# A change to a kernel

A Trainium2 kernel in raw Bass. Each change is traced through the code before it is run; then its result is given, and at the end why.

## The inputs

From the reference program:

~~~python
kernel_name = 'mk_gps_d1_gnn_r8_0d0820'
~~~

The reference program's inputs, by name, type and shape:

~~~text
x: float32 [1250, 512]
src: int32 [40000]
dst: int32 [40000]
L0_gnn_W1: float32 [512, 1024]
L0_gnn_b1: float32 [1024]
L0_gnn_W2: float32 [1024, 512]
L0_gnn_b2: float32 [512]
L0_gnn_eps: float32 [1]
L0_mix_W_qkv: float32 [1536, 512]
L0_mix_W_out: float32 [512, 512]
L0_mix_b_out: float32 [512]
L0_ffn_router_w: float32 [16, 512]
L0_ffn_router_b: float32 [16]
L0_ffn_w1: float32 [16, 256, 512]
L0_ffn_b1: float32 [16, 256]
L0_ffn_w2: float32 [16, 512, 256]
L0_ffn_b2: float32 [16, 512]
~~~

## The kernel

This version passes the check below. Parts that the changes do not touch are left out, as marked.

~~~python
from contextlib import ExitStack
import concourse.bass as bass
from concourse import mybir
P = 128
N = 1250
D = 512
NT = 10
LAST = N - (NT - 1) * P
KD = D // P
HEADS, DH = 8, 64
PAIRS = HEADS // 2
BLOCKS = [(0, 418), (418, 416), (834, 416)]
BW = 418
FC_TILES = [range(0, 3), range(3, 6), range(6, 8), range(8, 10)]
LN_GROUPS = NT // 2
NEEDS = [-(-(o + n) // P) for o, n in BLOCKS]
HID = 1024
KH = HID // P
EDGES = 40000
CE = 125
CP = 80
CJ = 4
NC = CP * CJ
WD = 16
NW = NT * P // WD
WPG = P // WD
WCOL = NT * WD
RING = 2
WBUF = 8
OHW = P + WCOL
RW = max(-(-EDGES * WD // (N * CE)) + 1, 1) * OHW
USUAL = [-(-EDGES * max(0, min(WD, N - w * WD)) // (N * CE)) + 1 for w in range(NW)]
FIRST = [sum(USUAL[:w]) for w in range(NW + 1)]
HALVES = [sorted({0, n // 2}) for n in USUAL]
BEFORE = [sum(len(h) for h in HALVES[:w]) for w in range(NW + 1)]
EXP = 16
DFF = 256
KF = DFF // P
EW = KD * DFF + KF * D
MAXT = 2 * N // P + EXP + 5
EPS = 1e-5
SCALE = DH ** -0.5
CAP = NT * P
XS_ROWS = EXP * CAP + 6 * P
FILLS = [range(i * (XS_ROWS // P) // HEADS * P, (i + 1) * (XS_ROWS // P) // HEADS * P) for i in range(HEADS)]
FAR_DOWN = -3.0e38
WHOLE = 12582912.0
FAR = 1000.0
def layer(nc, x, src, dst, wqkv, wo, bo, gw1, gb1, gw2, gb2, geps, rw, rb, ew, eb1, eb2, out):
    f32r = mybir.dt.float32r
    f32, f16, bf16, i32 = mybir.dt.float32, mybir.dt.float16, mybir.dt.bfloat16, mybir.dt.int32
    ALU = mybir.AluOpType
    ACT = mybir.ActivationFunctionType
    X = mybir.AxisListType.X
    xn_rows = nc.dram_tensor("xn_rows", [NT * P, D], f32, kind="Internal").ap()
    xs = nc.dram_tensor("slots", [XS_ROWS, D], f32, kind="Internal").ap()
    with ExitStack() as ctx:
        def sb(name, shape, dt=f32):
            return ctx.enter_context(nc.sbuf_tensor(name, shape, dt))
        def sem(name):
            return ctx.enter_context(nc.semaphore(name))
        SLAB = 198848
        SLAB_AT = -(-nc.sbuf_base // 32) * 32
        arena = sb("arena", [P, SLAB // 4])
        def at(a, shape, parts=P):
            n = 1
            for s in shape:
                n *= s
            v = arena[0:parts, a // 4:a // 4 + n]
            if len(shape) == 2:
                v = v.rearrange("p (a b) -> p a b", b=shape[1])
            if len(shape) == 3:
                v = v.rearrange("p (a b c) -> p a b c", b=shape[1], c=shape[2])
            return v
        def split_tensor(name, a, shape):
            return nc.alloc_sbuf_tensor_at(name, [P] + shape, f32r, offset=SLAB_AT + a, align_bytes=8)
        A_T, RINGB, VALB = 0, 10240, 24576
        XN, RSTT, SET0 = 27216, 47696, 68176
        SETB = 3 * 4 * N + 120
        TMPK = SET0 + SETB
        SET1 = 88416
        NPB = 2
        RSTB = RINGB + 7680
        SPAREB = RSTB + 4 * D
        QT, KT, VT = 117408, 137408, 157888
        XR = VT + 4 * NT * D
        K32, Q32, VAT = SET0, VT, SET1 + 8192
        PROBS = SET0 + 4 * PAIRS * N
# ... lines 89 to 100 left out
        NCP = NC + max(USUAL)
# ... lines 102 to 126 left out
        w1, w2 = at(W1RAW, [KD, HID]), at(W2RAW, [KH, D])
        w2_lo = split_tensor("w2_lo", W2RAW, [KH, D])
        w2_hi = split_tensor("w2_hi", VT, [KH, D])
        HB = 3 * P
        h_hi = split_tensor("h_hi", HHI, [KH, HB])
        h_lo = split_tensor("h_lo", HHI + 4 * KH * HB, [KH, HB])
        h_32 = at(HHI + 4 * KH * HB, [KH, HB])
        xr = at(VT + NT * D * 4, [NT, D])
        x2n_t = at(VT + NT * D * 4 - 4096, [2, KD, P])
        x2n = at(XN, [NT, D])
        E_BASE = 16384 // 4
        def expert_at(e):
            return E_BASE + (EXP - 1 - e) * EW
        S = 4 * (E_BASE + EXP * EW)
        xg = at(S, [2, D])
        xg_t = at(S + 4096, [2, KD, P])
        hg_t = at(S + 8192, [2, KF, P])
        y_sb = at(S + 10240, [2, D])
        yg = at(0, [2, NT, D])
        def small(k, *shape):
            return at(640 * k, list(shape))
        logits, prob, tmp, oh1, oh2, rank, gates = (small(k, NT, EXP) for k in range(7))
        red, red2, red3, top_e, sums_red, sums_red2 = (at(4480 + 40 * k, [NT]) for k in range(6))
        total, ntile, tstart, tend, skip = (at(4736 + 64 * k, [EXP]) for k in range(5))
        tef, tsum = at(5120, [MAXT]), at(5280, [MAXT])
        many = at(5440, [EXP, NT])
        cum = at(6080, [EXP, EXP])
        tcmp = at(7104, [MAXT, EXP])
        tskip = at(9664, [MAXT, EXP])
        gates_t = at(S + 14336, [NT * P], parts=EXP)
        w1_now = at(S + 19456, [2, KD * DFF])
        ident = sb("ident", [P, P])
        spare_col = sb("spare_col", [CE, 2, 1])
        spare_f = sb("spare_f", [CE, 4])
        spare_i = sb("spare_i", [CE, 1], i32)
        bias_b2, bias_bo = sb("bias_b2", [P, D]), sb("bias_bo", [P, D])
        iota16 = sb("iota16", [P, WCOL], f16)
# ... lines 164 to 172 left out
        minrow = sb("minrow", [1, 2 * NW])
        bounds = sb("bounds", [1, NW, 2], i32)
        extras = sb("extras", [1, NW // 2], i32)
        valid = sb("valid", [P, NT])
        einv = sb("einv", [P, EXP])
        thr = sb("thr", [P, NT])
        tidx = sb("tidx", [P, MAXT])
        below = sb("below", [P, EXP, EXP])
        eps_c = sb("eps_c", [P, 1])
        eps1 = sb("eps1", [P, 1])
        b1 = sb("b1", [P, KH])
        rw_sb = sb("rw_sb", [P, KD, EXP])
        rb_sb = sb("rb_sb", [P, EXP])
        b2_sb = sb("b2_sb", [EXP, D])
        eb1_sb = sb("eb1_sb", [P, EXP * KF])
        ebase = sb("ebase", [P, EXP])
        seen = sb("seen", [P, EXP], bf16)
        seen_f = sb("seen_f", [P, EXP])
        tbase = sb("tbase", [P, MAXT], i32)
        stats = sb("stats", [P, NT, 6])
        mv = sb("mv", [P, NT, 2])
        std = sb("std", [P, NT])
        rstd = sb("rstd", [P, NT])
        gate = sb("gate", [P, 2, NT])
        slot = sb("slot", [P, 2, NT], i32)
        te = sb("te", [P, MAXT], i32)
        lies_at = sb("lies_at", [P, MAXT], i32)
        npair = sb("npair", [P, 1], i32)
        bank = [ctx.enter_context(nc.psum_tensor(f"bank{i}", [P, 512], f32)) for i in range(8)]
        AV, AW, NB = 4, (5, 7), 6
        def window_at(w):
            return bank[AW[w // 2 % 2]][:, w % 2 * WCOL:w % 2 * WCOL + WCOL]
        x_in = [sem(f"x_in{i}") for i in range(LN_GROUPS)]
        edges_in, bias_in, b1_in, rw_in, rb_in, b2_in, eps_in = (
# ... lines 207 to 213 left out
        dve_chain, var_ready, std_ready, xn_ready = (sem(s) for s in ("dve_chain", "var_ready", "std_ready", "xn_ready"))
# ... lines 215 to 231 left out
        out_ps, out_added = sem("out_ps"), sem("out_added")
        w2_hi_ready, w2_lo_ready = sem("w2_hi_ready"), sem("w2_lo_ready")
        wo_hi_ready, wo_lo_ready, o_hi_ready = (sem(n) for n in ("wo_hi_ready", "wo_lo_ready", "o_hi_ready"))
        w1_hi_ready, w1_lo_ready, rst_hi_ready, rst_lo_ready = (
            sem(n) for n in ("w1_hi_ready", "w1_lo_ready", "rst_hi_ready", "rst_lo_ready"))
        hid_ps, hid_hi, hid_lo = sem("hid_ps"), sem("hid_hi"), sem("hid_lo")
        mix_ps, x2_ready = sem("mix_ps"), sem("x2_ready")
        var2_ready, std2_ready, x2n_ready, x2nt_ps, x2nt_saved, logit_ps = (
            sem(s) for s in ("var2_ready", "std2_ready", "x2n_ready", "x2nt_ps", "x2nt_saved", "logit_ps"))
        shifted_ready, exp_ready, mask_ready, rank_ps, slots_ready, route_ready = (
            sem(s) for s in ("shifted_ready", "exp_ready", "mask_ready", "rank_ps", "slots_ready", "route_ready"))
        gates_ready, gt_ps, gt_saved, gb_ps, gb_added = (
            sem(s) for s in ("gates_ready", "gt_ps", "gt_saved", "gb_ps", "gb_added"))
# ... lines 245 to 256 left out
        def rows(t):
            return LAST if t == NT - 1 else P
# ... lines 259 to 262 left out
        NPROJ = len(projections)
        steps = [(p, b, t) for p in range(PAIRS) for b in range(len(BLOCKS)) for t in range(NT)]
        NS = len(steps)
        NM = PAIRS * len(BLOCKS)
        NPRE = NPROJ + NT
        HIGH_FROM = 8
        PREP, FROM, EARLY = 4, 8, 16
        EVERY = 1.675
        pe_after, act_after, dve_after = ([[] for _ in range(NPRE + NS)] for _ in range(3))
        def start(w):
            return FROM + w * (NPRE - FROM) / EARLY if w < EARLY else NPRE + (w - EARLY) * EVERY
        summed = []
        def used(made):
            return made + (2 if made >= NPRE - 1 else 1)
# ... lines 277 to 297 left out
        def _(sp):
            xv = x[0:(NT - 1) * P, :].rearrange("(t p) d -> p t d", p=P)
            def tiles_of_x(i, landed):
                sp.dma_start(xr[:, 2 * i:min(2 * i + 2, NT - 1), :],
                             xv[:, 2 * i:min(2 * i + 2, NT - 1), :]).then_inc(landed, 16)
            def columns_of_w(i, landed):
                sp.dma_start(w_qkv[:, (i + 1) % 3, :, :], wqkv[:, :, i * D:(i + 1) * D]).then_inc(landed, 16)
# ... lines 305 to 319 left out
            for i, fill in enumerate(FILLS):
                sp.wait_ge(qk_ps, 1 + i * NS // len(FILLS))
                sp.dma_start(xs[fill.start:fill.stop, :].rearrange("(t p) d -> p t d", p=P),
                             zeros.unsqueeze(1).to_broadcast([P, len(fill) // P, D])).then_inc(zero_filled, 16)
                if i == 5:
                    sp.dma_start(w_o[:, :, :], wo).then_inc(wo_in, 16)
            def expert(e):
                sp.dma_start(arena[:, expert_at(e):expert_at(e) + EW], ew[e]).then_inc(ew_in[e], 16)
            def rows_of(i):
                return xs[bass.ds(sp.value_load(tbase[0:1, bass.ds(i, 1)], min_val=0, max_val=XS_ROWS - P), P), :]
# ... lines 330 to 338 left out
            sp.dma_start(w2[:, :, :], gw2).then_inc(w2_in, 16)
            sp.wait_ge(hid_ps, KH * len(FC_TILES))
            for e in (0, 9, 10, 11, EXP - 1):
                expert(e)
# ... lines 343 to 364 left out
        def _(pool):
            count = [0]
            def link(ins):
                count[0] += 1
                ins.then_inc(pool_chain, 1)
                pool.wait_ge(pool_chain, count[0])
# ... lines 371 to 396 left out
            link(pool.memset(ones[:, :], 1.0))
            def ramp(t, pattern, base=0, per_partition=0):
                link(pool.iota(t, pattern=pattern, base=base, channel_multiplier=per_partition,
                               allow_small_or_imprecise_dtypes=True))
            ramp(iota16[:, :], [[1, WCOL]])
            ramp(win_idx[:, :], [[1, NW]])
            ramp(chunk_idx[:, :], [[1, CJ]], 0, CJ)
            ramp(chunk_neg[:, :], [[-1, CJ]], 0, -CJ)
            ramp(einv[:, :], [[-1, EXP]], EXP)
            ramp(thr[:, :], [[P, NT]])
            ramp(tidx[:, :], [[1, MAXT]])
            ramp(ebase[:, :], [[CAP, EXP]])
            pool.sem_inc(consts_ready, 1)
            pool.wait_ge(bias_in, 32)
            link(pool.tensor_tensor(bias_b2[:, :], bias_b2[:, :], bias_bo[:, :], ALU.add))
            pool.sem_inc(bias_ready, 1)
            pool.wait_ge(edge_ps, 1)
            link(pool.memset(zeros, 0.0))
            pool.sem_inc(zeros_ready, 1)
            def split_pair(p):
                pool.wait_ge(proj_saved, 6 * (p + 1))
                for hi, lo, of, ready in ((k_hi, k_lo, k_t, k_split), (q_hi, q_lo, q_t, q_split)):
                    link(pool.tensor_copy(hi[p][:, :], of[:, p, :]))
                    link(pool.tensor_tensor(lo[p][:, :], of[:, p, :], hi[p][:, :].bitcast(f32), ALU.subtract))
                    pool.sem_inc(ready, 1)
            def window_columns(w):
                if w == 0:
                    pool.wait_ge(chunks_ready, 1)
                if w >= WBUF:
                    pool.wait_ge(onehots_ready, BEFORE[w - WBUF + 1])
                n = USUAL[w]
                lo = pool.value_load(bounds[0:1, w, 0:1], min_val=0, max_val=NC - 1)
                to = window_cols[:, w % WBUF, :, 0:n]
                link(pool.tensor_copy(to, edge_cols[:, :, bass.ds(lo, n)]))
                link(pool.tensor_scalar(to[:, 0, :], to[:, 0, :], float(-WCOL * w), None, ALU.add))
                pool.sem_inc(cols_ready, 1)
# ... lines 433 to 435 left out
            def link_spare(ins):
                ins.then_inc(spare_chain, 1)
                pool.reg_add(links, links, 1)
                pool.wait_ge(spare_chain, pool.snap(links, min_val=1, max_val=16 * NW * NC))
                pool.sem_inc(spare_waited, 1)
            def spare_chunks(w):
                both = pool.value_load(extras[0:1, w // 2:w // 2 + 1], min_val=0, max_val=2 * NC)
                with pool.If(both > 0):
                    pool.wait_ge(xn_stored, 16)
                    for v in (w, w + 1):
                        spare_window(v)
            def spare_window(w):
                extra = pool.value_load(bounds[0:1, w, 1:2], min_val=0, max_val=NC)
                with pool.If(extra > 0):
# ... lines 450 to 452 left out
                    with pool.Fori(0, extra):
                        pool.wait_ge(spare_used, pool.snap(pairs, min_val=0, max_val=NW * NC) + 1)
                        pool.sem_inc(spare_waited, 1)
                        link_spare(pool.tensor_copy(
                            spare_col[:, :, :], edge_cols[:, :, bass.ds(pool.snap(chunk, min_val=0, max_val=NC - 1), 1)]))
# ... lines 458 to 469 left out
                        pool.indirect_dma_start(
                            out=spare_rows, out_offset=None, in_=xn_rows,
                            in_offset=bass.IndirectOffsetOnAxis(ap=spare_i[:, :], axis=0)).then_inc(spare_in, 16)
                        pool.tensor_scalar(spare_to, iota16[0:CE, 0:P], to, None, ALU.is_equal).then_inc(spare_ready, 1)
                        pool.reg_add(pairs, pairs, 1)
                        pool.reg_add(chunk, chunk, 1)
                    pool.wait_ge(spare_ready, pool.snap(pairs, min_val=1, max_val=NW * NC))
                    pool.sem_inc(spare_waited, 1)
            for _, what, i in sorted([(start(max(w - 4, 0)), "cols", w) for w in range(NW)]
                                     + [(6 * (p + 1) + 0.5, "split", p) for p in range(PAIRS)]
# ... lines 480 to 484 left out
            for t in (8, 9) + tuple(range(8)):
                r = rows(t)
                pool.wait_ge(base_in[t // 2], 48 if t // 2 == LN_GROUPS - 1 else 32)
                pool.tensor_tensor(xr[0:r, t, :], xr[0:r, t, :], xn[0:r, t, :], ALU.add).then_inc(base_ready, 1)
            pool.wait_ge(zero_filled, 16 * HEADS)
            for t in range(NT):
                pool.wait_ge(slots_ready, 1 + sum(1 for tiles in FC_TILES if tiles[-1] < t))
                for k in range(2):
                    pool.indirect_dma_start(
                        out=xs, out_offset=bass.IndirectOffsetOnAxis(ap=slot[0:rows(t), k, t:t + 1], axis=0),
                        in_=x2n[0:rows(t), t, :], in_offset=None).then_inc(scattered, 16)
            pool.wait_ge(xg_in[1], 16)
            pool.wait_ge(mix_ps, NT)
            late = [3, 4, 5, 6, 7, 8, 12, 13, 14]
            def load_next():
                e = late.pop(0)
                pool.dma_start(arena[:, expert_at(e):expert_at(e) + EW], ew[e]).then_inc(ew_in[e], 16)
            load_next()
            load_next()
# ... lines 504 to 521 left out
        def _(act):
            copy = ACT.Copy
            def deviation(i):
                act.wait_ge(var_ready, i + 1)
                act.activation(std[:, 2 * i:2 * i + 2], std[:, 2 * i:2 * i + 2], ACT.Sqrt).then_inc(std_ready, 1)
            def save_turned(t):
                act.wait_ge(xnt_ps, t + 1)
                act.activation(xn_t[:, :, t * P:(t + 1) * P],
                               bank[6 + t % 2][:, :].rearrange("p (k n) -> p k n", k=KD),
                               copy).then_inc(xnt_saved, 1)
# ... lines 532 to 569 left out
            def save_attention(m):
                p, b = m // len(BLOCKS), m % len(BLOCKS)
                o, n = BLOCKS[b]
                act.wait_ge(av_step, NT * (m + 1))
                act.activation(o_hi[p][:, o:o + n], bank[AV][:, 0:n], copy).then_inc(o_hi_ready, 1)
# ... lines 575 to 603 left out
            def exponents(f):
                tt = slice(FC_TILES[f][0], FC_TILES[f][-1] + 1)
                act.wait_ge(shifted_ready, f + 1)
                act.activation(prob[:, tt, :], logits[:, tt, :], ACT.Exp).then_inc(exp_ready, 1)
# ... lines 608 to 611 left out
            for f, tiles in enumerate(FC_TILES):
                n = min(N, tiles[-1] * P + P) - tiles[0] * P
                if tiles[0]:
                    act.wait_ge(mix_ps, tiles[0])
                for m in range(KH):
                    if tiles[0] == 0:
                        act.activation(w2_hi[:, m, :], w2[:, m, :], copy).then_inc(w2_hi_ready, 1)
                    act.wait_ge(hid_ps, g + 1)
                    act.activation(h_32[:, m, 0:n], bank[g % 4][:, 0:n], ACT.Relu, bias=b1[:, m:m + 1])
                    act.activation(h_hi[:, m, 0:n], bank[g % 4][:, 0:n], ACT.Relu,
                                   bias=b1[:, m:m + 1]).then_inc(hid_hi, 1)
                    g += 1
                    if tiles[0] and m == 5:
                        exponents(f - 1)
                for t in tiles:
                    act.wait_ge(var2_ready, t + 1)
                    act.activation(std[:, t:t + 1], std[:, t:t + 1], ACT.Sqrt).then_inc(std2_ready, 1)
                    act.wait_ge(x2nt_ps, t + 1)
                    if t >= 2:
                        act.wait_ge(logit_ps, t - 1)
                    act.activation(x2n_t[:, t % 2, :, :], bank[6][:, :].rearrange("p (k n) -> p k n", k=KD),
                                   copy).then_inc(x2nt_saved, 1)
            act.wait_ge(mix_ps, NT)
            for e in range(1, 3):
                act.dma_start(arena[:, expert_at(e):expert_at(e) + EW], ew[e]).then_inc(ew_in[e], 16)
            exponents(len(FC_TILES) - 1)
            for tiles in FC_TILES[:-1]:
# ... lines 639 to 664 left out
        def _(dve):
            count = [0]
            def link(ins):
                count[0] += 1
                ins.then_inc(dve_chain, 1)
                dve.wait_ge(dve_chain, count[0])
            def spread(i):
                dve.wait_ge(x_in[i], 32 if i == LN_GROUPS - 1 else 16)
                if i == LN_GROUPS - 1:
                    dve.wait_ge(xpad_ready, 1)
                for t in (2 * i, 2 * i + 1):
                    ins = dve.bn_stats(stats[:, t, :], xr[:, t, :])
                link(ins)
                for t in (2 * i, 2 * i + 1):
                    ins = dve.bn_aggr(mv[:, t, :], stats[:, t, :])
                link(ins)
                dve.tensor_scalar_add(std[:, 2 * i:2 * i + 2], mv[:, 2 * i:2 * i + 2, 1], EPS).then_inc(var_ready, 1)
            spread(0)
            for i in range(LN_GROUPS):
# ... lines 684 to 687 left out
                for t in (2 * i, 2 * i + 1):
                    dve.tensor_scalar(xn[:, t, :], xr[:, t, :], mv[:, t, 0:1], rstd[:, t:t + 1],
                                      ALU.subtract, ALU.mult).then_inc(xn_ready, 1)
            dve.wait_ge(edges_in, 32)
            dve.wait_ge(consts_ready, 2)
# ... lines 693 to 702 left out
            dve.scalar_tensor_tensor(out=val_f, in0=val_f, scalar=float(WD), in1=off_i,
                                     op0=ALU.mult, op1=ALU.add).then_inc(edge_ready, 1)
            for jj in range(CJ):
                dve.tensor_scalar(marks[:, 0, :, jj], win_idx[:, :], last5[:, jj:jj + 1], FAR, ALU.is_gt, ALU.mult)
# ... lines 707 to 713 left out
            link(last)
            dve.tensor_reduce(marks2, marks.rearrange("p a w j -> p (a w) j"), X, ALU.min).then_inc(marks_ready, 1)
            dve.wait_ge(mins_ps, 1)
            dve.tensor_reduce(mincol[:, :], bank[AW[0]][0:NW, 0:2 * CP].rearrange("w (a p) -> w a p", a=2), X,
                              ALU.min).then_inc(mincol_ready, 1)
            dve.wait_ge(min_ps, 1)
            link(dve.tensor_copy(minrow[:, :], bank[NB][0:1, 0:2 * NW]))
# ... lines 721 to 746 left out
            def do(what, i, half=0):
                if what == "window":
# ... lines 749 to 752 left out
                    if i >= RING:
                        dve.wait_ge(onehots_used, FIRST[i - RING] + min(k0 + n, USUAL[i - RING]))
                    hot = ring[:, i % RING * RW + k0 * OHW:i % RING * RW + (k0 + n) * OHW].rearrange(
                        "p (k c) -> p k c", c=OHW)
# ... lines 757 to 763 left out
                else:
# ... lines 765 to 769 left out
                    dve.scalar_tensor_tensor(out=rst, in0=xn_lo[i][:, :].bitcast(f32), scalar=eps1[:, 0:1],
                                             in1=rst, op0=ALU.mult, op1=ALU.add).then_inc(rst_ready, 1)
            for turn in range(FROM, NPRE):
                if HIGH_FROM < turn <= HIGH_FROM + NT:
# ... lines 774 to 781 left out
            def keep_rest(m):
                p, (o, n) = m // len(BLOCKS), BLOCKS[m % len(BLOCKS)]
                dve.wait_ge(o_hi_ready, m + 1)
                dve.tensor_tensor(o_lo[p][:, o:o + n], bank[AV][:, 0:n], o_hi[p][:, o:o + n].bitcast(f32),
                                  ALU.subtract).then_inc(av_saved, 1)
# ... lines 787 to 808 left out
            def add_out(t):
                r = rows(t)
                dve.wait_ge(base_ready, min(t + 3, NT))
                dve.wait_ge(bias_ready, 1)
                link(dve.tensor_tensor(xr[0:r, t, :], xr[0:r, t, :], bias_b2[0:r, :], ALU.add))
                dve.wait_ge(out_ps, t + 1)
                dve.tensor_tensor(xr[0:r, t, :], xr[0:r, t, :], bank[(5 + t) % 8][0:r, :], ALU.add).then_inc(out_added, 1)
# ... lines 816 to 825 left out
            def over_e(a, n):
                return a.unsqueeze(2).to_broadcast([P, n, EXP])
            def over_t(a, n):
                return a.unsqueeze(1).to_broadcast([P, n, EXP])
            def pick(f):
                tiles = FC_TILES[f]
                n, tt = len(tiles), slice(tiles[0], tiles[-1] + 1)
                lg, best, second = logits[:, tt, :], oh1[:, tt, :], oh2[:, tt, :]
                work, top, inv = tmp[:, tt, :], red[:, tt], over_t(einv[:, :], n)
                dve.wait_ge(logit_ps, tiles[-1] + 1)
                dve.wait_ge(rb_in, 16)
                lg_ps = bank[7][:, tiles[0] * EXP:(tiles[-1] + 1) * EXP].rearrange("p (t e) -> p t e", e=EXP)
                link(dve.tensor_tensor(lg, lg_ps, over_t(rb_sb[:, :], n), ALU.add))
                link(dve.tensor_reduce(top, lg, X, ALU.max))
                link(dve.tensor_tensor(lg, lg, over_e(top, n), ALU.subtract))
                dve.sem_inc(shifted_ready, 1)
                link(dve.scalar_tensor_tensor(out=work, in0=lg, scalar=0.0, in1=inv, op0=ALU.is_equal, op1=ALU.mult))
                link(dve.tensor_reduce(top, work, X, ALU.max))
                link(dve.tensor_tensor(best, inv, over_e(top, n), ALU.is_equal))
                link(dve.scalar_tensor_tensor(out=work, in0=best, scalar=FAR_DOWN, in1=lg, op0=ALU.mult, op1=ALU.add))
                link(dve.tensor_reduce(top, work, X, ALU.max))
                link(dve.tensor_tensor(work, work, over_e(top, n), ALU.is_equal))
                link(dve.tensor_tensor(work, work, inv, ALU.mult))
                link(dve.tensor_reduce(top, work, X, ALU.max))
                link(dve.tensor_tensor(second, inv, over_e(top, n), ALU.is_equal))
                mask_v = mask16[:, tiles[0] * EXP:(tiles[-1] + 1) * EXP].rearrange("p (t e) -> p t e", e=EXP)
                link(dve.tensor_tensor(mask_v, best, second, ALU.add))
                if tiles[-1] == NT - 1:
                    link(dve.tensor_scalar(mask_v[:, n - 1, :], mask_v[:, n - 1, :], valid[:, NT - 1:NT], None, ALU.mult))
                dve.sem_inc(mask_ready, 1)
            def place(f):
                tiles = FC_TILES[f]
                n, tt = len(tiles), slice(tiles[0], tiles[-1] + 1)
                at_rank = NT * EXP
                rank_v = bank[7][:, at_rank + tiles[0] * EXP:at_rank + (tiles[-1] + 1) * EXP].rearrange(
                    "p (t e) -> p t e", e=EXP)
                dve.wait_ge(rank_ps, f + 1)
                link(dve.tensor_tensor(rank[:, tt, :], rank_v, over_t(ebase[:, :], n), ALU.add))
                dve.tensor_tensor(tmp[:, tt, :], oh1[:, tt, :], rank[:, tt, :], ALU.mult)
                link(dve.tensor_tensor(gates[:, tt, :], oh2[:, tt, :], rank[:, tt, :], ALU.mult))
                dve.tensor_reduce(sums_red[:, tt], tmp[:, tt, :], X, ALU.add)
                link(dve.tensor_reduce(sums_red2[:, tt], gates[:, tt, :], X, ALU.add))
                dve.tensor_copy(slot[:, 0, tt], sums_red[:, tt])
                link(dve.tensor_copy(slot[:, 1, tt], sums_red2[:, tt]))
                dve.sem_inc(slots_ready, 1)
            def tally(f):
                tiles = FC_TILES[f]
                mask_v = mask16[:, tiles[0] * EXP:(tiles[-1] + 1) * EXP].rearrange("p (t e) -> p e t", e=EXP)
                link(dve.tensor_reduce(total, mask_v, X, ALU.add))
                link(dve.tensor_tensor(seen_f[:, :], seen_f[:, :], total, ALU.add))
                link(dve.tensor_copy(seen[:, :], seen_f[:, :]))
            def weigh(f):
                tiles = FC_TILES[f]
                n, tt = len(tiles), slice(tiles[0], tiles[-1] + 1)
                pr = prob[:, tt, :]
                dve.wait_ge(exp_ready, f + 1)
                link(dve.tensor_reduce(red2[:, tt], pr, X, ALU.add))
                link(dve.reciprocal(red3[:, tt], red2[:, tt]))
                link(dve.tensor_tensor(pr, pr, over_e(red3[:, tt], n), ALU.mult))
                dve.tensor_reduce(gate[:, 0, tt], pr, X, ALU.max)
                link(dve.tensor_tensor(tmp[:, tt, :], pr, oh2[:, tt, :], ALU.mult))
                dve.tensor_reduce(gate[:, 1, tt], tmp[:, tt, :], X, ALU.add)
                mask_v = mask16[:, tiles[0] * EXP:(tiles[-1] + 1) * EXP].rearrange("p (t e) -> p t e", e=EXP)
                link(dve.tensor_tensor(gates[:, tt, :], pr, mask_v, ALU.mult))
                dve.sem_inc(gates_ready, 1)
            dve.wait_ge(out_added, NT)
            g = 0
            for f, tiles in enumerate(FC_TILES):
                n = min(N, tiles[-1] * P + P) - tiles[0] * P
                for m in range(KH):
                    if tiles[0] == 0:
                        dve.wait_ge(w2_hi_ready, m + 1)
                        dve.scalar_tensor_tensor(out=w2_lo[:, m, :], in0=w2[:, m, :], scalar=1.0, in1=w2_hi[:, m, :].bitcast(f32),
                                                 op0=ALU.mult, op1=ALU.subtract).then_inc(w2_lo_ready, 1)
                    dve.wait_ge(hid_hi, g + 1)
                    dve.tensor_tensor(h_lo[:, m, 0:n], h_32[:, m, 0:n], h_hi[:, m, 0:n].bitcast(f32),
                                      ALU.subtract).then_inc(hid_lo, 1)
                    g += 1
                    if f and m == 4:
                        pick(f - 1)
                    if f and m == 7:
                        place(f - 1)
                        tally(f - 1)
                        weigh(f - 1)
                for t in tiles:
                    r = rows(t)
                    dve.wait_ge(mix_ps, t + 1)
                    link(dve.tensor_tensor(xr[0:r, t, :], xr[0:r, t, :], bank[4 + t % 2][0:r, :], ALU.add))
                    dve.sem_inc(x2_ready, 1)
                    link(dve.bn_stats(stats[:, t, :], xr[:, t, :]))
                    link(dve.bn_aggr(mv[:, t, :], stats[:, t, :]))
# ... lines 917 to 919 left out
                    dve.tensor_scalar(x2n[:, t, :], xr[:, t, :], mv[:, t, 0:1], rstd[:, t:t + 1],
                                      ALU.subtract, ALU.mult).then_inc(x2n_ready, 1)
            pick(len(FC_TILES) - 1)
            place(len(FC_TILES) - 1)
            link(dve.tensor_copy(total, bank[7][:, 2 * NT * EXP:2 * NT * EXP + EXP]))
            link(dve.tensor_tensor(many, total.unsqueeze(2).to_broadcast([P, EXP, NT]),
                                   thr[:, :].unsqueeze(1).to_broadcast([P, EXP, NT]), ALU.is_gt))
            link(dve.tensor_reduce(ntile, many, X, ALU.add))
            dve.tensor_scalar(skip, ntile, float(-P), float(CAP), ALU.mult, ALU.add)
            link(dve.tensor_tensor(cum, ntile.unsqueeze(1).to_broadcast([P, EXP, EXP]), below[:, :, :], ALU.mult))
            link(dve.tensor_reduce(tstart, cum, X, ALU.add))
            link(dve.tensor_tensor(tend, tstart, ntile, ALU.add))
            dve.tensor_scalar(red2[:, 0:1], tend[:, EXP - 1:EXP], 1.0, None, ALU.add)
            link(dve.tensor_tensor(tcmp, tidx[:, :].unsqueeze(2).to_broadcast([P, MAXT, EXP]),
                                   tend.unsqueeze(1).to_broadcast([P, MAXT, EXP]), ALU.is_ge))
            dve.tensor_reduce(tef, tcmp, X, ALU.add)
            dve.tensor_copy(npair[:, :], red2[:, 0:1])
            link(dve.tensor_tensor(tskip, tcmp, skip.unsqueeze(1).to_broadcast([P, MAXT, EXP]), ALU.mult))
            dve.tensor_scalar(te[:, :], tef, float(EXP - 1), None, ALU.min)
            dve.tensor_single_scalar(npair[:, :], npair[:, :], 1, op=ALU.arith_shift_right)
            link(dve.tensor_reduce(tsum, tskip, X, ALU.add))
            dve.tensor_scalar(lies_at[:, :], te[:, :], float(-EW), float(expert_at(0)), ALU.mult, ALU.add)
            link(dve.scalar_tensor_tensor(out=tbase[:, :], in0=tidx[:, :], scalar=float(P), in1=tsum,
                                          op0=ALU.mult, op1=ALU.add))
            dve.sem_inc(route_ready, 1)
            weigh(len(FC_TILES) - 1)
            for a in range(2):
                dve.sem_inc(y_saved[a], 1)
                dve.sem_inc(y_stored[a], 16)
            def take_w1(a, i):
                e = dve.value_load(te[0:1, bass.ds(i, 1)], min_val=0, max_val=EXP - 1)
                lies = dve.value_load(lies_at[0:1, bass.ds(i, 1)], min_val=expert_at(EXP - 1), max_val=expert_at(0))
                dve.wait_ge(w_ready, e + 1)
                dve.tensor_copy(w1_now[:, a, :], arena[:, bass.ds(lies, KD * DFF)]).then_inc(w1_ready[a], 1)
# ... lines 954 to 964 left out
            for t in range(NT):
# ... lines 966 to 972 left out
                dve.scalar_tensor_tensor(out=xr[0:r, t, :], in0=yg[0:r, 1, t, :], scalar=gate[0:r, 1, t:t + 1],
                                         in1=xr[0:r, t, :], op0=ALU.mult, op1=ALU.add).then_inc(res_ready, 1)
        @block.tensor
        def _(pe):
            pe.sem_inc(spare_used, 1)
            pe.wait_ge(consts_ready, 1)
            def turn_xn(t):
                pe.wait_ge(xn_ready, t + 1)
                if t >= 2:
                    pe.wait_ge(xnt_saved, t - 1)
                for k in range(KD):
                    ins = pe.transpose(bank[6 + t % 2][:, k * P:(k + 1) * P], xn[:, t, k * P:(k + 1) * P], ident[:, :])
                ins.then_inc(xnt_ps, 1)
# ... lines 986 to 1009 left out
            def product(w, of, at_slot, start, stop):
                return pe.matmul(window_at(w), of[:, at_slot:at_slot + P],
                                 of[:, at_slot + P:at_slot + OHW], start=start, stop=stop, skip_group_check=True)
            def count_pair(w, k):
                if k == 0 and w % 2 == 0 and w >= 4:
                    pe.wait_ge(window_saved, w // 2 - 1)
                if k in HALVES[w]:
                    pe.wait_ge(onehots_ready, BEFORE[w] + HALVES[w].index(k) + 1)
                product(w, ring, w % RING * RW + k * OHW, k == 0, k == USUAL[w] - 1).then_inc(onehots_used, 1)
# ... lines 1019 to 1044 left out
            def turn_sums(g):
                pe.wait_ge(rst_ready, g + 1)
                for k in range(KD):
                    ins = pe.transpose(bank[NB][:, k * P:(k + 1) * P], rst[:, k * P:(k + 1) * P], ident[:, :])
                ins.then_inc(rstt_ps, 1)
            def graph(turn):
                if turn == FROM:
                    pe.wait_ge(edge_saved, 2)
                for what in pe_after[turn]:
                    {"pair": count_pair, "sum": neighbours, "turn": turn_sums}[what[0]](*what[1:])
# ... lines 1055 to 1127 left out
            for t in range(NT):
                r = rows(t)
                pe.wait_ge(av_saved, NM - len(BLOCKS) + sum(1 for o, n in BLOCKS if o < t * P + r))
                if t >= 8:
                    pe.wait_ge(out_added, t - 7)
                for p in range(PAIRS):
                    for i, (o, w) in enumerate(((o_hi, w_o_hi), (o_hi, w_o_lo), (o_lo, w_o_hi))):
                        ins = pe.matmul(bank[(5 + t) % 8][0:r, :], o[p][:, t * P:t * P + r], w[p][:, :],
                                        start=(p == 0 and i == 0), stop=(p == PAIRS - 1 and i == 2))
                ins.then_inc(out_ps, 1)
            def mix(t, first, hidden):
                r = rows(t)
                c = (t - first) * P
                if t >= 2:
                    pe.wait_ge(x2_ready, t - 1)
                for m in range(KH):
                    if t == first:
                        pe.wait_ge(hid_lo, hidden + m + 1)
                    for i, (h, w) in enumerate(((h_hi, w2_hi[:, m, :]), (h_lo, w2_hi[:, m, :]), (h_hi, w2_lo[:, m, :]))):
                        ins = pe.matmul(bank[4 + t % 2][0:r, :], h[:, m, c:c + r], w,
                                        start=(m == 0 and i == 0), stop=(m == KH - 1 and i == 2))
                ins.then_inc(mix_ps, 1)
            def turn_x2n(t):
                pe.wait_ge(x2n_ready, t + 1)
                if t:
                    pe.wait_ge(x2nt_saved, t)
                for k in range(KD):
                    ins = pe.transpose(bank[6][:, k * P:(k + 1) * P], x2n[:, t, k * P:(k + 1) * P], ident[:, :])
                ins.then_inc(x2nt_ps, 1)
            def route(t):
                pe.wait_ge(x2nt_saved, t + 1)
                f = sum(1 for tiles in FC_TILES if tiles[-1] < t)
                if f and t == FC_TILES[f][0]:
                    pe.wait_ge(slots_ready, f)
                for k in range(KD):
                    ins = pe.matmul(bank[7][:, t * EXP:(t + 1) * EXP], x2n_t[:, t % 2, k, :], rw_sb[:, k, :],
                                    start=(k == 0), stop=(k == KD - 1))
                ins.then_inc(logit_ps, 1)
            def ranks(f):
                def ahead(to, of, mask, start, stop):
                    return pe.matmul(bank[7][:, to * EXP:(to + 1) * EXP], of[:, :], mask, start=start, stop=stop,
                                     skip_group_check=True)
                tiles = FC_TILES[f]
                masks = [mask16[:, t * EXP:(t + 1) * EXP] for t in tiles]
                pe.wait_ge(mask_ready, f + 1)
                for i, t in enumerate(tiles):
                    ahead(NT + t, ones, seen[:, :], True, False)
                    for mask in masks[:i]:
                        ahead(NT + t, ones, mask, False, False)
                    ins = ahead(NT + t, tri, masks[i], False, True)
                if tiles[-1] == NT - 1:
                    ahead(2 * NT, ones, seen[:, :], True, False)
                    for mask in masks:
                        ins = ahead(2 * NT, ones, mask, False, mask is masks[-1])
                ins.then_inc(rank_ps, 1)
# ... lines 1183 to 1185 left out
            for f, tiles in enumerate(FC_TILES):
                o = tiles[0] * P
                n = min(N, tiles[-1] * P + P) - o
                for m in range(KH):
# ... lines 1190 to 1193 left out
                    if g == 0 or g == KH // 2:
                        pe.wait_ge(w1_lo_ready, KD if g == 0 else 2 * KD)
                    for k in range(KD):
                        for i, (w, r) in enumerate(((w1_hi, rst_hi), (w1_hi, rst_lo), (w1_lo, rst_hi))):
                            ins = pe.matmul(bank[g % 4][:, 0:n], w[k][:, m * P:(m + 1) * P], r[k][:, o:o + n],
                                            start=(k == 0 and i == 0), stop=(k == KD - 1 and i == 2))
                    ins.then_inc(hid_ps, 1)
                    g += 1
                    if o and m == 1:
                        turn_x2n(tiles[0] - 1)
                        route(tiles[0] - 2)
                    if o and m == 3:
                        route(tiles[0] - 1)
                    if o and m == 6:
                        ranks(f - 1)
                pe.wait_ge(w2_lo_ready, KH)
                pe.wait_ge(out_added, NT)
                for t in tiles:
                    mix(t, tiles[0], g - KH)
                    if t - 1 in tiles:
                        turn_x2n(t - 1)
                    if t - 2 in tiles:
                        route(t - 2)
            route(NT - 2)
            turn_x2n(NT - 1)
            route(NT - 1)
            ranks(len(FC_TILES) - 1)
            def turn_rows(a):
                for k in range(KD):
                    ins = pe.transpose(bank[4 + a][:, k * P:(k + 1) * P], xg[:, a, k * P:(k + 1) * P], ident[:, :])
                ins.then_inc(xgt_ps[a], 1)
            def turn_gates(f):
                pe.wait_ge(gates_ready, f + 1)
                for t in FC_TILES[f]:
                    if t >= 2:
                        pe.wait_ge(gt_saved, t - 1)
                    pe.transpose(bank[t % 2][0:EXP, 0:P], gates[:, t, :], ident[:, :]).then_inc(gt_ps, 1)
            for f in range(len(FC_TILES) - 1):
                turn_gates(f)
            pe.wait_ge(x2_ready, NT)
            for a in range(2):
                pe.wait_ge(xg_in[a], 16)
# ... lines 1236 to 1273 left out
def kernel(x, src, dst, L0_gnn_W1, L0_gnn_b1, L0_gnn_W2, L0_gnn_b2, L0_gnn_eps, L0_mix_W_qkv, L0_mix_W_out,
# ... lines 1275 to 1278 left out
    def by_partition(w):
        w = np.asarray(w)
        return np.ascontiguousarray(w.reshape(-1, P, w.shape[1]).transpose(1, 0, 2))
# ... lines 1282 to 1293 left out
    args = [nc.dram_tensor(k, a.shape, mybir.dt.from_np(a.dtype), kind="ExternalInput").ap() for k, a in arrays.items()]
    out = nc.dram_tensor("out", (N, D), mybir.dt.float32, kind="ExternalOutput").ap()
# ... lines 1296 to 1299 left out
~~~

## The check

Each version is built for the chip and then run in the instruction-level simulator with its race detector on. The run must end, and the outputs must be finite and agree with the reference within bounds. A version can fail by a data race, a semaphore race, a deadlock, NaN or inf, wrong values, a read of memory that it has not written, or a refusal by the build. The simulator fills memory that was never written with NaN and refuses most reads of bytes that still belong to an earlier tile.

## Change 1, to the kernel above

~~~diff
--- before.py
+++ after.py
@@ -11,7 +11,7 @@
 PAIRS = HEADS // 2
 BLOCKS = [(0, 418), (418, 416), (834, 416)]
 BW = 418
-FC_TILES = [range(0, 3), range(3, 6), range(6, 8), range(8, 10)]
+FC_TILES = [range(0, 3), range(3, 6), range(6, 9), range(9, 10)]
 LN_GROUPS = NT // 2
 NEEDS = [-(-(o + n) // P) for o, n in BLOCKS]
 HID = 1024
@@ -133,7 +133,7 @@
         h_32 = at(HHI + 4 * KH * HB, [KH, HB])
         xr = at(VT + NT * D * 4, [NT, D])
         x2n_t = at(VT + NT * D * 4 - 4096, [2, KD, P])
-        x2n = at(XN, [NT, D])
+        x2n = at(VALB, [NT, D])
         E_BASE = 16384 // 4
         def expert_at(e):
             return E_BASE + (EXP - 1 - e) * EW
@@ -148,11 +148,12 @@
         logits, prob, tmp, oh1, oh2, rank, gates = (small(k, NT, EXP) for k in range(7))
         red, red2, red3, top_e, sums_red, sums_red2 = (at(4480 + 40 * k, [NT]) for k in range(6))
         total, ntile, tstart, tend, skip = (at(4736 + 64 * k, [EXP]) for k in range(5))
-        tef, tsum = at(5120, [MAXT]), at(5280, [MAXT])
+        tef, tsum = at(5120, [1], parts=MAXT), at(5280, [1], parts=MAXT)
+        cols = at(5360, [3], parts=MAXT)
         many = at(5440, [EXP, NT])
         cum = at(6080, [EXP, EXP])
-        tcmp = at(7104, [MAXT, EXP])
-        tskip = at(9664, [MAXT, EXP])
+        tcmp = at(7104, [EXP], parts=MAXT)
+        tskip = at(9664, [EXP], parts=MAXT)
         gates_t = at(S + 14336, [NT * P], parts=EXP)
         w1_now = at(S + 19456, [2, KD * DFF])
         ident = sb("ident", [P, P])
@@ -176,7 +177,7 @@
         valid = sb("valid", [P, NT])
         einv = sb("einv", [P, EXP])
         thr = sb("thr", [P, NT])
-        tidx = sb("tidx", [P, MAXT])
+        tidx = sb("tidx", [MAXT, 1])
         below = sb("below", [P, EXP, EXP])
         eps_c = sb("eps_c", [P, 1])
         eps1 = sb("eps1", [P, 1])
@@ -188,16 +189,15 @@
         ebase = sb("ebase", [P, EXP])
         seen = sb("seen", [P, EXP], bf16)
         seen_f = sb("seen_f", [P, EXP])
-        tbase = sb("tbase", [P, MAXT], i32)
+        table = sb("table", [1, 3, MAXT], i32)
+        te, lies_at, tbase = (table[:, c, :] for c in range(3))
         stats = sb("stats", [P, NT, 6])
         mv = sb("mv", [P, NT, 2])
         std = sb("std", [P, NT])
         rstd = sb("rstd", [P, NT])
         gate = sb("gate", [P, 2, NT])
         slot = sb("slot", [P, 2, NT], i32)
-        te = sb("te", [P, MAXT], i32)
-        lies_at = sb("lies_at", [P, MAXT], i32)
-        npair = sb("npair", [P, 1], i32)
+        npair = sb("npair", [1, 1], i32)
         bank = [ctx.enter_context(nc.psum_tensor(f"bank{i}", [P, 512], f32)) for i in range(8)]
         AV, AW, NB = 4, (5, 7), 6
         def window_at(w):
@@ -235,7 +235,7 @@
         w1_hi_ready, w1_lo_ready, rst_hi_ready, rst_lo_ready = (
             sem(n) for n in ("w1_hi_ready", "w1_lo_ready", "rst_hi_ready", "rst_lo_ready"))
         hid_ps, hid_hi, hid_lo = sem("hid_ps"), sem("hid_hi"), sem("hid_lo")
-        mix_ps, x2_ready = sem("mix_ps"), sem("x2_ready")
+        mix_ps, x2_ready, table_ready, table_ps = (sem(n) for n in ("mix_ps", "x2_ready", "table_ready", "table_ps"))
         var2_ready, std2_ready, x2n_ready, x2nt_ps, x2nt_saved, logit_ps = (
             sem(s) for s in ("var2_ready", "std2_ready", "x2n_ready", "x2nt_ps", "x2nt_saved", "logit_ps"))
         shifted_ready, exp_ready, mask_ready, rank_ps, slots_ready, route_ready = (
@@ -404,7 +404,7 @@
             ramp(chunk_neg[:, :], [[-1, CJ]], 0, -CJ)
             ramp(einv[:, :], [[-1, EXP]], EXP)
             ramp(thr[:, :], [[P, NT]])
-            ramp(tidx[:, :], [[1, MAXT]])
+            ramp(tidx[:, :], [[0, 1]], 0, 1)
             ramp(ebase[:, :], [[CAP, EXP]])
             pool.sem_inc(consts_ready, 1)
             pool.wait_ge(bias_in, 32)
@@ -621,7 +621,7 @@
                     act.activation(h_hi[:, m, 0:n], bank[g % 4][:, 0:n], ACT.Relu,
                                    bias=b1[:, m:m + 1]).then_inc(hid_hi, 1)
                     g += 1
-                    if tiles[0] and m == 5:
+                    if tiles[0] and m == (KH - 1 if f == len(FC_TILES) - 1 else 5):
                         exponents(f - 1)
                 for t in tiles:
                     act.wait_ge(var2_ready, t + 1)
@@ -901,12 +901,14 @@
                     dve.tensor_tensor(h_lo[:, m, 0:n], h_32[:, m, 0:n], h_hi[:, m, 0:n].bitcast(f32),
                                       ALU.subtract).then_inc(hid_lo, 1)
                     g += 1
-                    if f and m == 4:
+                    short = f == len(FC_TILES) - 1
+                    if f and m == (KH - 1 if short else 4):
                         pick(f - 1)
-                    if f and m == 7:
+                    if f and m == KH - 1:
                         place(f - 1)
                         tally(f - 1)
-                        weigh(f - 1)
+                        if not short:
+                            weigh(f - 1)
                 for t in tiles:
                     r = rows(t)
                     dve.wait_ge(mix_ps, t + 1)
@@ -930,18 +932,21 @@
             link(dve.tensor_reduce(tstart, cum, X, ALU.add))
             link(dve.tensor_tensor(tend, tstart, ntile, ALU.add))
             dve.tensor_scalar(red2[:, 0:1], tend[:, EXP - 1:EXP], 1.0, None, ALU.add)
-            link(dve.tensor_tensor(tcmp, tidx[:, :].unsqueeze(2).to_broadcast([P, MAXT, EXP]),
-                                   tend.unsqueeze(1).to_broadcast([P, MAXT, EXP]), ALU.is_ge))
-            dve.tensor_reduce(tef, tcmp, X, ALU.add)
-            dve.tensor_copy(npair[:, :], red2[:, 0:1])
-            link(dve.tensor_tensor(tskip, tcmp, skip.unsqueeze(1).to_broadcast([P, MAXT, EXP]), ALU.mult))
-            dve.tensor_scalar(te[:, :], tef, float(EXP - 1), None, ALU.min)
-            dve.tensor_single_scalar(npair[:, :], npair[:, :], 1, op=ALU.arith_shift_right)
+            link(dve.tensor_scalar(tcmp, tend[0:MAXT, :], tidx[:, :], None, ALU.is_le))
+            link(dve.tensor_reduce(tef, tcmp, X, ALU.add))
+            link(dve.tensor_tensor(tskip, tcmp, skip[0:MAXT, :], ALU.mult))
+            dve.tensor_scalar(cols[:, 0:1], tef, float(EXP - 1), None, ALU.min)
             link(dve.tensor_reduce(tsum, tskip, X, ALU.add))
-            dve.tensor_scalar(lies_at[:, :], te[:, :], float(-EW), float(expert_at(0)), ALU.mult, ALU.add)
-            link(dve.scalar_tensor_tensor(out=tbase[:, :], in0=tidx[:, :], scalar=float(P), in1=tsum,
+            dve.tensor_scalar(cols[:, 1:2], cols[:, 0:1], float(-EW), float(expert_at(0)), ALU.mult, ALU.add)
+            link(dve.scalar_tensor_tensor(out=cols[:, 2:3], in0=tidx[:, :], scalar=float(P), in1=tsum,
                                           op0=ALU.mult, op1=ALU.add))
+            dve.sem_inc(table_ready, 1)
+            dve.tensor_copy(npair[:, :], red2[0:1, 0:1])
+            link(dve.tensor_single_scalar(npair[:, :], npair[:, :], 1, op=ALU.arith_shift_right))
+            dve.wait_ge(table_ps, 1)
+            link(dve.tensor_copy(table[:, :, :], bank[2][0:1, 0:3 * MAXT].rearrange("p (c n) -> p c n", c=3)))
             dve.sem_inc(route_ready, 1)
+            weigh(len(FC_TILES) - 2)
             weigh(len(FC_TILES) - 1)
             for a in range(2):
                 dve.sem_inc(y_saved[a], 1)
@@ -1141,6 +1146,8 @@
                 if t >= 2:
                     pe.wait_ge(x2_ready, t - 1)
                 for m in range(KH):
+                    if t == NT - 1 and m == 5:
+                        ranks(len(FC_TILES) - 2)
                     if t == first:
                         pe.wait_ge(hid_lo, hidden + m + 1)
                     for i, (h, w) in enumerate(((h_hi, w2_hi[:, m, :]), (h_lo, w2_hi[:, m, :]), (h_hi, w2_lo[:, m, :]))):
@@ -1199,12 +1206,13 @@
                                             start=(k == 0 and i == 0), stop=(k == KD - 1 and i == 2))
                     ins.then_inc(hid_ps, 1)
                     g += 1
-                    if o and m == 1:
+                    short = f == len(FC_TILES) - 1
+                    if o and m == (3 if short else 1):
                         turn_x2n(tiles[0] - 1)
                         route(tiles[0] - 2)
-                    if o and m == 3:
+                    if o and m == (6 if short else 3):
                         route(tiles[0] - 1)
-                    if o and m == 6:
+                    if o and m == 6 and not short:
                         ranks(f - 1)
                 pe.wait_ge(w2_lo_ready, KH)
                 pe.wait_ge(out_added, NT)
@@ -1214,10 +1222,13 @@
                         turn_x2n(t - 1)
                     if t - 2 in tiles:
                         route(t - 2)
-            route(NT - 2)
             turn_x2n(NT - 1)
             route(NT - 1)
             ranks(len(FC_TILES) - 1)
+            pe.wait_ge(table_ready, 1)
+            for c in range(3):
+                ins = pe.transpose(bank[2][0:1, c * MAXT:(c + 1) * MAXT], cols[:, c:c + 1], ident[0:MAXT, 0:MAXT])
+            ins.then_inc(table_ps, 1)
             def turn_rows(a):
                 for k in range(KD):
                     ins = pe.transpose(bank[4 + a][:, k * P:(k + 1) * P], xg[:, a, k * P:(k + 1) * P], ident[:, :])
~~~

### Trace

1. Hunks in order.
 - `FC_TILES` becomes 3, 3, 3, 1 tiles.
 - `x2n` moves from XN (27216) to VALB (24576).
 - `tef`, `tsum`, `tcmp`, `tskip` and a new `cols` spread the MAXT = 19+16+5 = 40 entries over 40 partitions; `tidx` becomes [40, 1].
 - `te`, `lies_at`, `tbase` become rows of `table` [1, 3, 40]; `npair` becomes [1, 1].
 - `table_ready` and `table_ps` are new; the `tidx` ramp runs per partition.
 - ACT: `exponents(2)` moves to m = 7 of the last group.
 - DVE: `pick(2)` moves to m = 7; `weigh(2)` moves behind `route_ready`; the table chain is rewritten.
 - PE: `ranks(2)` moves into `mix(9)` at m = 5; the turn and route calls of the last group move to m = 3 and m = 6; `route(NT - 2)` goes; three transposes into bank 2 are added.

2. Group widths. f = 2 has n = 1152 - 768 = 384, exactly HB = 384. f = 3 has n = 1250 - 1152 = 98. Slots in `h_hi` and the columns of `mix`, `c = (t - first) * P`, reach 256 + 128 = 384. They fit.

3. `x2n` at 24576 spans 20480 bytes, to 45056. Does it meet an expert loaded early? Expert e lies at 16384 + (15 - e) * 8192. Expert 15 ends at 24576 and expert 11 starts at 49152, so the early loads 0, 9, 10, 11, 15 miss it. Experts 12, 13, 14 overlap it, as they overlapped the old place, and they stand last in `late`. What lived in 24576..27216 comes from the edge preparation and lines 89 to 126, which are partly left out. The printed names (VALB, then XN) suggest edge values used before the feed-forward; DVE writes `x2n` only after `out_added` and `mix_ps`. Nothing printed contradicts the move, though the layout of the split `w1` is not shown.

4. Does the last group deadlock? ACT, in f = 2 at t = 8, waits `x2nt_ps` 9, which `turn_x2n(8)` gives at PE f = 3, m = 3. PE reaches it after hidden groups m = 0..3, whose banks 0..3 held f = 2's m = 4..7; ACT and DVE handle those before the tile loop of f = 2. `turn_x2n(8)` needs `x2n_ready` 9 and `x2nt_saved` 8; `turn_x2n(7)` ran in f = 2 at t = 8. At t = 8 ACT also wants `logit_ps` 7, which `route(6)` gave in that same trip. ACT then proceeds.

5. At m = 3 PE also runs `route(7)`, and at m = 6 `route(8)`, bringing `logit_ps` to 9. DVE's `pick(2)` stands after its own m = 7 subtraction and waits `logit_ps` 9: met. Its `shifted_ready` 3 releases ACT's `exponents(2)`, which stands after ACT's m = 7 activation, so `hid_hi` for m = 7 is already sent. `mix(9)` gets all its `hid_lo` counts before `pick(2)`. At m = 5 `ranks(2)` waits `mask_ready` 3, set at the end of `pick(2)`; `place(2)` then receives `rank_ps` 3. The cycle does not exist.

6. Is bank 7 safe with the early `ranks(2)`? DVE's bank read in `pick(2)` precedes `mask_ready` 3; PE's next write to bank 7 waits for it. `route(9)` is the first tile of f = 3 and waits `slots_ready` 3, after `place(2)` has read bank 7. The open accumulation of `mix(9)` is in bank 4 + 1 = 5, so the start flag in bank 7 clears none of its bits. `seen` for `ranks(2)` comes from the linked `tally(1)`. `tally(2)` runs after `rank_ps` 3, so it does not overwrite `seen` under a reader.

7. The removed `route(NT - 2)`: routes 0..9 each still occur once, with `route(8)` at m = 6 and `route(9)` at the tail, so `logit_ps` ends at 10. `turn_gates(2)` needs `gates_ready` 3, now from `weigh(2)` behind `route_ready`. PE issues the table transposes before `turn_gates`, so DVE's `table_ps` wait is served first. `gates_ready` counts keep the order f = 0, 1, 2, 3.

8. Table arithmetic. `tend[0:MAXT, :]` against scalar `tidx` with `is_le` equals the old tidx >= tend. `total` is the same on all partitions because `ones` is the stationary operand. Byte spans: `cols` 5360..5372, before `many` at 5440; nothing overlaps. The largest value is 34816, exact in fp32.

9. The transposes: `cols[:, c:c + 1]` is [40, 1], `ident[0:40, 0:40]`, output [1, 40] in fp32, columns 0..119 of bank 2. The last ACT reader of bank 2 (g = 30) preceded `hid_hi`, which DVE awaited long before `table_ready`. The DVE copy out waits `table_ps`. Only one PSUM input is used, and int32 is written to SBUF. This is legal and ordered. `cols` itself: column 0 is written, then the linked `tsum` reduce follows, then column 1 reads column 0; the wait of that link covers the earlier instruction of the in-order queue. Column 2 is linked before `table_ready`.

10. The neighbours of `npair`. The old order was `tensor_copy(npair)`, then `link(... tskip ...)` with its wait on `dve_chain`, then `te`, then the shift. The new order is:
 `dve.tensor_copy(npair[:, :], red2[0:1, 0:1])`
 `link(dve.tensor_single_scalar(npair[:, :], npair[:, :], 1, op=ALU.arith_shift_right))`
 Does any wait stand between them? `link` attaches its increment to the shift and waits after it, so its wait comes too late for the shift's read of what the copy wrote. The copy carries no increment. The nearest earlier wait belongs to the link of `cols[:, 2:3]`, before the copy was issued.

11. Can queue order excuse it? The Trainium skill's VectorE page says the drain between VectorE instructions does not make a same-engine read after write safe, and that a following op can read a one-column result stale; it names a semaphore or an intervening op as the remedy. Here the shift directly follows the copy, reads the same 4 bytes in place and writes them. The printed DVE code puts a link between such dependent pairs: `place`, `weigh`, `tally` and the old form of this very pair. The access is unordered on every schedule.

12. Remaining places. `red2[0:1, 0:1]` was written before several links, so the copy's source is ordered. `weigh(2)` uses tiles 6..8 of `tmp`, `gates` and `red2`, after `npair` has read `red2[:, 0:1]`. The `route_ready` increment follows a linked copy, so the SP reader of `tbase` is served.

13. Weighing. Group regrouping, waits, banks and operands hold on the printed lines. The `x2n` move rests partly on unseen layout and is a lesser risk. The certain fault is the unlinked copy and shift on `npair`, where the deleted interleaving took away the only wait. The forecast is that the race detector reports this read after write on VectorE; a data race comes first.

Verdict before the run: it fails with a data race (chance of passing: 10 in 100).

### Result

The version failed with a data race.

~~~text
RaceCondition: Single-core race (core 0)
READ(npair) without proper synchronization with prior op WRITE(npair) which is DVE instruction #819, but this READ is only synchronized with DVE instructions through #818.
Prior Instruction I-15785 : DVE TensorCopy out=[dt.int32@npair_set:[[1, 1], [1, 1]]] in=[dt.float32@arena_set+1130:[[49712, 1], [1, 1]]] 
Current Instruction I-15786 : DVE TensorScalarPtr out=[dt.int32@npair_set:[[1, 1], [1, 1]]] in=[dt.int32@npair_set:[[1, 1], [1, 1]], 1] op0=AluOpType.arith_shift_right reverse0=False op1=AluOpType.bypass reverse1=False apply_transpose=False is_tensor_scalar_addr=False is_scalar_tensor_tensor=False is_tensor_tensor_scan=False negate_second_output=False  update:S[dve_chain]++1
~~~

## Trying a fix

Step 10 found this fault: the message's unsynchronized READ(npair) is the in-place shift I-15786, the prior WRITE is the copy I-15785, DVE instruction #819, and the reader's wait reaches only #818. The copy needs its own increment and a wait before the shift.

~~~diff
--- before.py
+++ after.py
@@ -942,5 +942,5 @@
                                           op0=ALU.mult, op1=ALU.add))
             dve.sem_inc(table_ready, 1)
-            dve.tensor_copy(npair[:, :], red2[0:1, 0:1])
+            link(dve.tensor_copy(npair[:, :], red2[0:1, 0:1]))
             link(dve.tensor_single_scalar(npair[:, :], npair[:, :], 1, op=ALU.arith_shift_right))
             dve.wait_ge(table_ps, 1)
~~~

The link makes the shift wait for the copy's completion; its own count on dve_chain stays consistent, because link counts every increment. The wait needs nothing from PE, so it adds no deadlock. Bank 2 is safe from turn_gates(2) onward, since gates_ready 3 follows the linked table copy. The remaining risk is a hidden fault in the left-out expert phase, which the first run did not finish, or in the moved x2n. A pass is likely. Chance of passing: 87 in 100.

The patched version passed the check.

The run confirms that linking the copy closes the race and that no second fault shows in this check; the patched version was not run on a chip. The patch cures the fault and keeps every part of the change. It gives up only the back-to-back issue of copy and shift. The forecast's doubts about the expert phase and the moved `x2n` rested on left-out lines; the whole run passed, though neither was tested alone.

## Why change 1 failed

The deciding rule is the one in the skill page on VectorE: the DRAIN does not make a same-engine read-after-write safe. Before the change, `link(dve.tensor_tensor(tskip, tcmp, ...))` stood between copy and shift. Its wait on `dve_chain` covered the copy too, which precedes the linked instruction in the in-order queue.

Here the one-element value is a stream operand, not a per-partition scalar operand as in the page's `[P,1]` measurement. The page also measured a `tensor_copy` that read the tail of a just-written tile stale, so a chip is likely harmed too (not run).

The trace in hindsight. The forecast was right, for the right cause: steps 10 and 11 decided it.

Step 3 rested on left-out lines for what else uses 24576 to 27216; the patched version keeps that move and passed, so in the simulator it holds. The same pass bears out the absence of a deadlock in steps 4 to 7 and the transposes of step 9. No second fault was named.

To carry over. When a change moves or removes what stood between two dependent VectorE instructions, check that a wait covering the first still precedes the second; a link on the second alone orders only what follows it.
